# A change to a kernel

A Trainium2 kernel in raw Bass. Each change is traced through the code before it is run; then its result is given, and at the end why.

## The inputs

From the reference program:

~~~python
kernel_name = 'mk_sandwich_d2_jaxref_r4_8460d9'
~~~

The reference program's inputs, by name, type and shape:

~~~text
L0_attn_tokens: float32 [2, 1024, 512]
L0_attn_Wqg: float32 [512, 3072]
L0_attn_Wkv: float32 [512, 3072]
L0_attn_Wo: float32 [2048, 512]
L0_attn_ls_iaw: float32 [16]
L0_attn_ls_hws: float32 [16]
L0_ffn_gate_up_packed: int32 [2816, 64]
L0_ffn_gate_up_scales: float16 [4, 2816]
L0_ffn_down_packed: int32 [512, 176]
L0_ffn_down_scales: float16 [11, 512]
L1_attn_Wq: float32 [512, 512]
L1_attn_Wk: float32 [128, 512]
L1_attn_Wv: float32 [128, 512]
L1_attn_Wo: float32 [512, 512]
L1_ffn_gate_w: float32 [1408, 512]
L1_ffn_up_w: float32 [1408, 512]
L1_ffn_down_w: float32 [512, 1408]
L1_ffn_gate_s: float32 [1408]
L1_ffn_up_s: float32 [1408]
L1_ffn_down_s: float32 [512]
~~~

## The kernel

This version passes the check below. Parts that the changes do not touch are left out, as marked.

~~~python
import math
from collections import namedtuple
from contextlib import ExitStack
import concourse.bass as bass
from concourse import mybir
F32 = mybir.dt.float32
F32R = mybir.dt.float32r
BF16 = mybir.dt.bfloat16
F16 = mybir.dt.float16
I32 = mybir.dt.int32
ALU = mybir.AluOpType
ACT = mybir.ActivationFunctionType
AX = mybir.AxisListType
P = 128
B, N, D = 2, 1024, 512
NT = N // P
KD = D // P
H0, DK, DV = 16, 64, 128
HW = DK + DV
INTER = 1408
KI = INTER // P
G1, GS1, HD1 = 8, 4, 16
C1 = D + 2 * G1 * HD1
LN_EPS, RMS_EPS, NORM_EPS = 1e-5, 1e-6, 1e-12
# ... lines 25 to 30 stand in the diff
    def __enter__(self):
        return self
# ... lines 33 to 38 left out
    def part(self, name):
        p = Stage(self.nc, name)
        p.ctx, p.sems = self.ctx, self.sems
        return p
    def sb(self, name, shape, dt=F32):
        return self.ctx.enter_context(self.nc.sbuf_tensor(f"{self.name}_{name}", shape, dt))
    def ps(self, name, shape=(P, 512), dt=F32):
        return self.ctx.enter_context(self.nc.psum_tensor(f"{self.name}_{name}", list(shape), dt))
    def sem(self, name):
        s = self.ctx.enter_context(self.nc.semaphore(f"{self.name}_{name}"))
        self.sems.append(s)
        return s
class Region:
    def __init__(self, nc, base, tag, lo=0):
        self.nc, self.base, self.tag, self.at = nc, base, tag, lo
    def sb(self, name, shape, dt=F32):
        t = self.nc.alloc_sbuf_tensor_at(f"{self.tag}_{name}", shape, dt, offset=self.base + 4 * self.at)
        self.at += math.prod(shape[1:]) * {F32: 4, F32R: 4, I32: 4, F16: 2}[dt] // 4
        return t
# ... lines 58 to 60 left out
    def tensor(self, pe, t):
        pass
    def scalar(self, act, t):
        pass
    def vector(self, dve, t):
        pass
class Chain:
    def __init__(self, eng, sem):
        self.eng, self.sem, self.count, self.base = eng, sem, 0, 0
# ... lines 70 to 81 left out
    for _ in range(3):
        link(dve.scalar_tensor_tensor(out=tmp, in0=y, scalar=-0.5, in1=x, op0=ALU.mult, op1=ALU.mult))
        link(dve.tensor_tensor(tmp, tmp, y, ALU.mult))
        link(dve.scalar_tensor_tensor(out=y, in0=tmp, scalar=1.5, in1=y, op0=ALU.add, op1=ALU.mult))
# ... lines 86 to 93 left out
    for scale in COLUMN_SCALES:
        link(dve.scalar_tensor_tensor(out=tmp, in0=x, scalar=y, in1=y, op0=ALU.mult, op1=ALU.mult))
        link(dve.scalar_tensor_tensor(out=y, in0=tmp, scalar=-3 * scale * scale, in1=y, op0=ALU.add, op1=ALU.mult))
# ... lines 97 to 100 left out
    s_fill, s_ident, s_scal, s_e, s_fillm = (st.sem(n) for n in ("fill", "ident", "scal", "e", "fillm"))
# ... lines 102 to 104 left out
        def _(sp):
            for j, name in enumerate(("ls_iaw", "ls_hws")):
                sp.dma_start(raw[:, j, :], K[name].rearrange("(o h) -> o h", o=1).to_broadcast([P, H0])).then_inc(s_scal, 16)
# ... lines 108 to 120 left out
        def _(act):
            act.wait_ge(s_scal, 32)
            act.activation(K["scal"][:, 0:2, :], raw[:], ACT.Exp).then_inc(s_e, 1)
# ... lines 124 to 126 left out
            dve.tensor_copy(K["ident_r"][:], K["ident"][:])
            dve.tensor_copy(K["ident_b"][:], K["ident"][:])
# ... lines 129 to 135 left out
    SLOTS = 6
    def __init__(self, st, mem, tr_ps, K, x_in, prefetch=()):
        self.K, self.x_in, self.prefetch, self.tr_ps = K, x_in, prefetch, tr_ps
# ... lines 139 to 141 left out
        self.spare = st.sb("spare", [P, 1])
        self.s_load = [st.sem(f"load{t}") for t in range(NT)]
        self.s_stat, self.s_hat, self.s_tr, self.s_dve = st.sem("stat"), st.sem("hat"), st.sem("tr"), st.sem("dve")
        self.s_xt_hi, self.s_xt_lo, self.s_prefetch = st.sem("xt_hi"), st.sem("xt_lo"), st.sem("prefetch")
# ... lines 146 to 151 left out
        for dst, source in self.prefetch:
# ... lines 153 to 157 left out
        link = Chain(dve, self.s_dve)
        link.body(self.links)
        tiles = range(half * NT // 2, (half + 1) * NT // 2)
        cols = slice(half * NT // 2, (half + 1) * NT // 2)
# ... lines 162 to 191 left out
        xT, dst = self.K["xT"], slice(t * P, (t + 1) * P)
# ... lines 193 to 195 left out
def enter_first(nc, st, K, x_in, prefetch):
    e = EnterTokens(st, st, [st.ps(f"tr{i}") for i in range(2)], K, x_in, prefetch)
    with nc.Block() as block:
        @block.sync
        def _(sp):
            for t in range(4):
                e.load(sp, t)
            e.fetch(sp)
            for t in range(4, NT):
                e.load(sp, t)
            e.fetched(sp)
        @block.tensor
        def _(pe):
            for t in range(NT):
                e.transposes(pe, t)
        @block.scalar
        def _(act):
            e.hat(act, 0)
            e.hat(act, 1)
            for t in range(NT):
                e.xt_hi(act, t)
                if t + 2 < NT:
                    e.hat(act, t + 2)
        @block.vector
        def _(dve):
            e.moments(dve, 0)
            e.xt_lo(dve, 0)
            e.xt_lo(dve, 1)
# ... lines 224 to 230 stand in the diff
    ident, xT = K["ident"], K["xT"]
    if bufs:
        lhs, x_sb, new_sb, hat_sb, u_sb = bufs
# ... lines 234 to 241 left out
    order = [(t, c) for t in range(NT) for c in range(CH)]
    if between:
        order = [(t, c) for t in range(2) for c in range(CH - 1)] + [(t, CH - 1) for t in range(2)] + order[2 * CH:]
# ... lines 245 to 247 left out
    spare = st.sb("spare", [P, 1])
    stats, mv = st.sb("stats", [P, 2, 6]), st.sb("mv", [P, 2, 2])
    sm = [st.sb(f"sm{i}", [P, 4, 2]) for i in range(2)]
    s_load, s_store = [st.sem("load0"), st.sem("load1")], [st.sem("store0"), st.sem("store1")]
    s_u, s_new, s_stat, s_hat, s_tr = st.sem("u"), st.sem("new"), st.sem("stat"), st.sem("hat"), st.sem("tr")
    s_lhs_hi, s_lhs_lo, s_mm = st.sem("lhs_hi"), st.sem("lhs_lo"), st.sem("mm")
    s_xt_hi, s_xt_lo, s_dve = st.sem("xt_hi"), st.sem("xt_lo"), st.sem("dve")
# ... lines 255 to 363 left out
    def vector(dve):
        link = Chain(dve, s_dve)
# ... lines 366 to 393 left out
        for t in range(NT):
# ... lines 395 to 428 left out
            dve.scalar_tensor_tensor(out=u_sb[p][:], in0=y, scalar=rstd[:, 0:1], in1=x_sb[p][:], op0=ALU.mult, op1=ALU.add).then_inc(s_u, 1)
# ... lines 430 to 438 left out
            xt_lo(NT - 2)
        extra.vector(dve, NT)
# ... lines 441 to 447 stand in the diff
            (w_raw[:, :, DK + HW:2 * HW], wq[:, :, bass.ds(n * HW + DK, DV)]),
            (w_raw[:, :, DK:DK + HW], wk[:, :, bass.ds(n * HW, HW)]))
def layer0_heads(nc, st, mem, K, Wqg, Wkv, fill_ps, sim_ps, agg_ps, wo, out0):
    ident, ident_r, xT, scal, oT = K["ident"], K["ident_r"], K["xT"], K["scal"], K["oT"]
    HALF = NT // 2
# ... lines 453 to 478 left out
    s_fill, s_free = st.sem("fill"), st.sem("free")
# ... lines 480 to 483 left out
    s_hc, s_dve = st.sem("hc"), st.sem("dve")
# ... lines 485 to 636 left out
        def sums_out(n):
            act.wait_ge(s_core, NT * n + NT + 2)
            act.activation(agg[:], agg_ps[:], ACT.Copy).then_inc(s_agg, 1)
            act.wait_ge(s_agg, n + 2)
            act.activation(osc[:], agg[:], ACT.Square).then_inc(s_asq, 1)
# ... lines 642 to 718 left out
        link = Chain(dve, s_dve)
# ... lines 720 to 835 left out
    def __init__(self, st, w, src, kc, cols, bufs=4, mem=None):
        self.w, self.src, self.kc, self.BUFS = w, src, kc, bufs
        self.raw = [(mem or st).sb(f"wraw{i}", [P, cols]) for i in range(bufs)]
        self.s_raw = [st.sem(f"sw_raw{i}") for i in range(bufs)]
        self.s_hi, self.s_lo = st.sem("sw_hi"), st.sem("sw_lo")
# ... lines 841 to 870 left out
        self.val = {"gu": mem.sb("val_gu", [P, KD, 2, P])}
# ... lines 872 to 891 left out
        scale = self.sc_gu[:] if which == "gu" else self.sc_down[:]
# ... lines 893 to 899 left out
        self.down = down_t.rearrange("(k p) o -> k p o", p=P)
# ... lines 901 to 909 left out
        for dst, source in gate_up_tile(raw, self.gate, self.up, i):
# ... lines 911 to 913 left out
class GateUp:
    ITEMS = [(0, 0), (1, 0), (0, 1), (1, 1)] + [(i, c) for i in range(2, KI) for c in range(2)]
    def __init__(self, st, mem, K, W, gu_ps, hT, wd, x_ready=None, sil_mem=None, flip=0):
        self.W, self.xT, self.hT, self.wd, self.gu_ps, self.x_ready = W, K["xT"], hT, wd, gu_ps, x_ready
# ... lines 918 to 922 left out
            W.val["down"] = mem.sb("val_down", [P, D])
# ... lines 924 to 926 left out
        self.s_mm, self.s_sil, self.s_h, self.s_dve = (st.sem(x) for x in ("mm", "sil", "h", "dve"))
# ... lines 928 to 939 left out
    def sync(self, sp, begun=0):
# ... lines 941 to 963 left out
    def tensor(self, pe, begun=0):
        for n in range(begun, len(self.ITEMS)):
            self.item(pe, n)
# ... lines 967 to 1017 left out
        link = Chain(dve, self.s_dve)
        link.body(self.links)
        for before in ("gu", "down"):
# ... lines 1021 to 1071 left out
    def h_ready(self, eng, t, c):
        eng.wait_ge(self.s_h, self.ITEMS.index((KI - 1, 0 if t < NT // 2 else 1)) + 1)
# ... lines 1074 to 1082 stand in the diff
        self.x_ready(pe, t)
        for a, (lo, up) in enumerate(((0, D), (D, C1))):
            if t >= 2:
                pe.wait_ge((self.s_q, self.s_kv)[a], t - 1)
            for k in range(KD):
                if t == 0 and a == 0:
                    self.weights.ready(pe, k)
                for x, y in PAIRS:
                    mm = pe.matmul(self.ps[t % 2][a][:, 0:up - lo], self.xT[x][:, k, t * P:(t + 1) * P], self.w[y][:, k, lo:up],
                                   start=(k == 0 and (x, y) == PAIRS[0]), stop=(k == KD - 1 and (x, y) == PAIRS[-1]))
# ... lines 1093 to 1128 stand in the diff
        self.gu, self.first, self.second, self.free = gu, first, second, free
    def sync(self, sp, t):
        if t == self.first - 2:
# ... lines 1132 to 1137 left out
    def tensor(self, pe, t):
        if t == NT - 1:
            self.gu.item(pe, 0)
        if t == NT:
            self.gu.item(pe, 1, (0,))
        if t == NT + 1:
            self.gu.item(pe, 1, (1,))
    def scalar(self, act, t):
        if t == self.first:
            self.gu.hi_gu(act, 0)
        if t == self.second:
            self.gu.hi_gu(act, 1)
        if t == NT - 1:
            self.gu.silu(act, 0)
# ... lines 1152 to 1161 left out
    def __init__(self, st, hi, raw, lo, src):
        self.w, self.raw, self.src = (hi, lo), raw, src
        self.s_raw, self.s_hi, self.s_lo = [st.sem(f"wo_raw{i}") for i in range(H0)], st.sem("wo_hi"), st.sem("wo_lo")
# ... lines 1165 to 1174 left out
class EnterAhead(Extra):
    def __init__(self, e):
        self.e = e
# ... lines 1178 to 1186 left out
    def tensor(self, pe, t):
        for i in {2: (0, 1), 3: (2, 3), 6: (4, 5), 7: (6, 7)}.get(t, ()):
            self.e.transposes(pe, i)
    def scalar(self, act, t):
        for i in {2: (0, 1), 3: (2, 3), 6: (4, 5), 7: (6, 7)}.get(t, ()):
            self.e.xt_hi(act, i)
        for i in {1: (0, 1), 2: (2, 3), 5: (4, 5), 6: (6, 7)}.get(t, ()):
            self.e.hat(act, i)
    def vector(self, dve, t):
        for i in {2: (0, 1), 3: (2, 3), 6: (4, 5), 7: (6, 7)}.get(t, ()):
            self.e.xt_lo(dve, i)
        if t == 0:
# ... lines 1199 to 1230 stand in the diff
            used = min(512, (i + 1) * P - lo)
            P1.append((i, lo, max(used, 256), used))
    P2 = []
    for h in range(2):
        for k in range(4 * h + 4):
            first = max(0, k * P - h * 512)
            P2.append((h, k, min(first, 256), first))
    SLOTS, NP1 = len(P2), len(P1)
    ORDER = [(s, 0) for s in range(LAG)]
# ... lines 1240 to 1243 left out
    STEPS = len(ORDER)
    LAST = [ORDER.index((s, 1)) for s in range(SLOTS)]
    assert STEPS == PAIR * NP1
    def weigh_at(n):
        return [s for s in range(SLOTS) if LAST[s] + 3 == n]
    def fills(g):
        out = [(3, "m", g, 1, 0), (5, "m", g, 1, 1)] if g >= 0 else []
        if g >= 1:
# ... lines 1252 to 1261 stand in the diff
        AT[x[1] == "o"] += 1
# ... lines 1263 to 1479 stand in the diff
        self.w, self.weights, self.y_ps, self.tr_ps, self.u, self.gu = w, weights, y_ps, tr_ps, x_sb, gu
        self.new = [st.sb(f"new{i}", [P, D]) for i in range(2)]
        self.spare = st.sb("spare", [P, 1])
# ... lines 1483 to 1485 left out
        self.s_load, self.s_store = [st.sem(f"load{t}") for t in range(NT)], [st.sem(f"store{p}") for p in range(2)]
        self.s_ctr, self.s_chi, self.s_clo, self.s_mm = (st.sem(x) for x in ("ctr", "chi", "clo", "mm"))
        self.s_u, self.s_new, self.s_stat, self.s_hat = (st.sem(x) for x in ("u", "new", "stat", "hat"))
        self.s_tr, self.s_xt_hi, self.s_xt_lo, self.s_dve = (st.sem(x) for x in ("tr", "xt_hi", "xt_lo", "dve"))
# ... lines 1490 to 1585 left out
        link = Chain(dve, self.s_dve)
# ... lines 1587 to 1647 left out
def program(nc, T, out, stages=99):
    ctx = ExitStack()
    with ctx:
        def sb(name, shape, dt=F32):
            return ctx.enter_context(nc.sbuf_tensor(name, shape, dt))
        K = {"ident": sb("ident", [P, P]), "ident_r": sb("ident_r", [P, P], F32R), "ident_b": sb("ident_b", [P, P], BF16),
             "mask_q": sb("mask_q", [P, P], BF16), "mask_k": sb("mask_k", [P, P], BF16), "scal": sb("scal", [P, 3, H0]),
             "ls_iaw": T["ls_iaw"], "ls_hws": T["ls_hws"],
             "xT": [sb("xT_hi", [P, KD, N], F32R), sb("xT_lo", [P, KD, N], F32R)]}
        sb("tokens", [P, H0 * N])
        X = nc.sbuf_base - 4 * H0 * N
# ... lines 1659 to 1666 stand in the diff
        x0, x4 = (x.rearrange("b (t p) d -> b t p d", p=P) for x in (T["tokens"], out))
        def tile_of(x, b):
            return lambda t: x[b, t]
        for b in range(B):
            tag = "ab"[b]
            first_head = head_weights(K["w_raw"], T["Wqg"], T["Wkv"], 0)
            if b == 0:
                with Stage(nc, "ina") as st:
# ... lines 1675 to 1680 stand in the diff
                y_ps = [sim_ps[0][:, i * D:(i + 1) * D] for i in range(2)]
                tr_ps = [sim_ps[1][:, i * D:(i + 1) * D] for i in range(2)]
                gu_ps = [[x[:] for x in fill_ps], [agg_ps[:, i * NT // 2:(i + 1) * NT // 2, :].rearrange("p t d -> p (t d)") for i in range(2)]]
                st.sb("other", [P, OTHER])
                Y = nc.sbuf_base - 4 * OTHER
                def at(lo, part, base=Y):
                    return Region(nc, base, part + tag, lo)
# ... lines 1688 to 1702 left out
                W = Fp4Weights(gu_st, low, T["gu_words"], T["gu_scales"], T["down_words"], T["down_scales"], T["shift"])
                gu = GateUp(gu_st, low, K, W, gu_ps, hT, wd, lambda pe, c: pe.wait_ge(out0.s_xt_lo, (c + 1) * NT // 2), at(22528, "gu0"))
                out0 = finish_tokens(out_st, None, K, tile_of(x0, b), tile_of(mid[0], b), kc=H0, src=K["oT"], w=(wo_hi, wo_lo),
                                     y_ps=y_ps, tr_ps=tr_ps, bufs=(lhs, x_sb, new_sb, hat_sb, u_sb), chunks=((0, 8), (8, 15), (15, 16)),
                                     w_ready=wo.ready, src_ready=lambda act, t, c: heads.out_ready(act, c),
                                     between=lambda pe: heads.transposes_last(pe),
# ... lines 1709 to 1718 stand in the diff
                def first_lo(dve):
                    down.split_lo(dve, 0, 0)
                    down.split_lo(dve, 0, 1)
                with nc.Block() as block:
                    @block.sync
                    def _(sp):
                        heads.sync(sp)
                        out0.sync(sp)
                        gu.sync(sp, begun=2)
                        out0.stored(sp)
                        down.sync(sp)
                        down.stored(sp)
                    @block.tensor
                    def _(pe):
                        heads.tensor(pe)
# ... lines 1734 to 1754 stand in the diff
                y_ps, tr_ps = [out_st.ps(f"y{i}") for i in range(2)], [out_st.ps(f"tr{i}") for i in range(2)]
                wd = [down_st.sb(f"wd{i}", [P, KI, D], F32R) for i in range(2)]
# ... lines 1757 to 1764 left out
                W = PlainWeights(gu_st, T["gate1"], T["up1"], T["down1"], T["gate_s"], T["up_s"])
                hT = Region(nc, X, "gu1" + tag).sb("hT", [P, KI, N])
                gu = GateUp(gu_st, gu_st, K, W, gu_ps, hT, wd, lambda pe, c: pe.wait_ge(out1.s_xt_lo, (c + 1) * NT // 2), flip=1)
                out1 = OutTokens(out_st, K, tile_of(mid[1], b), tile_of(mid[2], b), K["ctx"], chi, clo, w, weights,
                                 [*y_ps, *gu_ps[1], *gu_ps[0]], tr_ps, x_sb, gu)
                ds, s_ds = down_st.sb("down_s", [P, D]), down_st.sem("ds")
# ... lines 1771 to 1795 left out
                    def _(pe):
                        out1.tensor(pe)
                        gu.tensor(pe, begun=2)
                        down.tensor(pe)
                    @block.scalar
                    def _(act):
                        out1.scalar(act)
                        gu.scalar(act, begun=1, last=first_hi)
                        down.scalar(act)
                    @block.vector
                    def _(dve):
                        out1.vector(dve)
                        gu.vector(dve, begun=1, last=first_lo)
                        down.vector(dve)
# ... lines 1810 to 1831 left out
    T = {k: nc.dram_tensor(f"in_{k}", arrays[k].shape, mybir.dt.from_np(arrays[k].dtype), kind="ExternalInput").ap() for k in _IN}
# ... lines 1833 to 1836 left out
~~~

## The check

Each version is built for the chip and then run in the instruction-level simulator with its race detector on. The run must end, and the outputs must be finite and agree with the reference within bounds. A version can fail by a data race, a semaphore race, a deadlock, NaN or inf, wrong values, a read of memory that it has not written, or a refusal by the build. The simulator fills memory that was never written with NaN and refuses most reads of bytes that still belong to an earlier tile.

## Change 1, to the kernel above

~~~diff
--- before.py
+++ after.py
@@ -25,6 +25,8 @@
 RSQRT_MAGIC = float(0x5F3759DF)
 OTHER = 27 * N
 PAIRS = ((0, 0), (0, 1), (1, 0))
+def place(t):
+    return (t + NT // 2) % NT
 class Stage:
     def __init__(self, nc, name):
         self.nc, self.name, self.ctx, self.sems = nc, name, ExitStack(), []
@@ -224,7 +226,7 @@
             e.moments(dve, 1)
             for t in range(2, NT):
                 e.xt_lo(dve, t)
-Finish = namedtuple("Finish", "sync stored tensor split_hi scalar split_lo vector s_xt_lo s_lhs_lo order")
+Finish = namedtuple("Finish", "sync stored tensor split_hi scalar split_lo vector s_xt_lo s_lhs_lo order s_store")
 Heads = namedtuple("Heads", "sync tensor scalar vector out_ready transposes_last")
 def finish_tokens(st, mem, K, x_in, x_out, *, kc, src, w, y_ps, tr_ps=None, norm="layer", y_scale=None, more=True, bufs=None, chunks=None,
                   weights=None, w_ready=None, src_ready=None, transpose=None, x_mem=None, hat_mem=None, extra=Extra(), between=None):
@@ -441,7 +443,7 @@
         if more:
             xt_lo(NT - 1)
         extra.vector(dve, NT + 1)
-    return Finish(sync, stored, tensor, split_hi, scalar, split_lo, vector, s_xt_lo, s_lhs_lo, order)
+    return Finish(sync, stored, tensor, split_hi, scalar, split_lo, vector, s_xt_lo, s_lhs_lo, order, s_store)
 def head_weights(w_raw, Wqg, Wkv, n):
     wq, wk = (x.rearrange("(k p) c -> p k c", p=P) for x in (Wqg, Wkv))
     return ((w_raw[:, :, 0:DK], wq[:, :, bass.ds(n * HW, DK)]),
@@ -1074,9 +1076,10 @@
     def down_ready(self, pe, k):
         pe.wait_ge(self.s_lod, k + 1)
 class QkvProjection(Extra):
-    def __init__(self, st, w_mem, raw_mem, K, src, ps, qkv, x_ready):
+    def __init__(self, st, w_mem, raw_free, K, src, ps, qkv, x_ready):
         w = [w_mem.sb(f"wqkv{i}", [P, KD, C1], F32R) for i in range(2)]
-        self.weights = SplitWeights(st, w, src.rearrange("(k p) c -> p k c", p=P), KD, C1, bufs=2, mem=raw_mem)
+        self.weights = SplitWeights(st, w, src.rearrange("(k p) c -> p k c", p=P), KD, C1, bufs=2, mem=w_mem)
+        self.raw_free = raw_free
         self.w, self.xT, self.ps, self.qkv, self.x_ready = w, K["xT"], ps, qkv, x_ready
         self.s_mm, self.s_q, self.s_kv = st.sem("mm"), st.sem("q"), st.sem("kv")
     def project(self, pe, t):
@@ -1093,36 +1096,29 @@
             mm.then_inc(self.s_mm, 1)
     def read_q(self, act, t):
         act.wait_ge(self.s_mm, 2 * t + 1)
-        act.activation(self.qkv[:, t, 0:D], self.ps[t % 2][0][:], ACT.Copy).then_inc(self.s_q, 1)
+        act.activation(self.qkv[:, place(t), 0:D], self.ps[t % 2][0][:], ACT.Copy).then_inc(self.s_q, 1)
     def read_kv(self, dve, t):
         dve.wait_ge(self.s_mm, 2 * t + 2)
-        dve.tensor_copy(self.qkv[:, t, D:C1], self.ps[t % 2][1][:, 0:C1 - D]).then_inc(self.s_kv, 1)
+        dve.tensor_copy(self.qkv[:, place(t), D:C1], self.ps[t % 2][1][:, 0:C1 - D]).then_inc(self.s_kv, 1)
     def sync(self, sp, t):
+        if t == 0:
+            self.raw_free(sp)
         if 0 <= t < KD:
             self.weights.load_one(sp, t)
+    AT = {5: (0, 1), 6: (2,), 7: (3,), NT: (4,)}
     def tensor(self, pe, t):
-        if t == NT - 1:
-            self.project(pe, 0)
-        if t == NT:
-            self.project(pe, 1)
-        if t == NT + 1:
-            for i in range(2, NT):
-                self.project(pe, i)
+        for i in self.AT.get(t, ()):
+            self.project(pe, i)
     def scalar(self, act, t):
         if 1 <= t <= KD:
             self.weights.split_hi_one(act, t - 1)
-        if t == NT:
-            self.read_q(act, 0)
-        if t == NT + 1:
-            for i in range(1, NT):
-                self.read_q(act, i)
+        for i in self.AT.get(t, ()):
+            self.read_q(act, i)
     def vector(self, dve, t):
         if 1 <= t <= KD:
             self.weights.split_lo_one(dve, t - 1)
-        if t == NT:
-            self.read_kv(dve, 0)
-        if t == NT + 1:
-            for i in range(1, NT):
+        for i in self.AT.get(t, ()):
+            if i < 4:
                 self.read_kv(dve, i)
 class GateUpAhead(Extra):
     def __init__(self, gu, first, second, free=None):
@@ -1199,32 +1195,28 @@
             self.e.moments(dve, 0)
         if t == 5:
             self.e.moments(dve, 1)
-def layer1_heads(nc, st, K):
+def layer1_heads(nc, st, mem, late, K, qkv_proj, down, fill_ps, p1_ps, p2_ps, sum_ps):
     ident, ident_r, ident_b, mask_q, mask_k = (K[x] for x in ("ident", "ident_r", "ident_b", "mask_q", "mask_k"))
     qkv, ctx = K["qkv"], K["ctx"]
     HALF, BANKS, RING, LAG, TRIPLE = NT // 2, 3, 6, 4, 3
     ROWS, MROW, PAIR = 64, 3 * HD1, 2
-    qa = [st.sb(f"qa{e}", [P, NT, PAIR, P], F32R) for e in range(2)]
-    ka = [st.sb(f"ka{e}", [P, NT, P], F32R) for e in range(2)]
-    va = [st.sb(f"va{e}", [P, NT, 32]) for e in range(2)]
-    late = K["late"]
+    ex = [[mem.sb(f"ex{c}{j}", [P, 512]) for j in range(GS1)] for c in range(RING)]
+    qa = [mem.sb(f"qa{e}", [P, NT, PAIR, P], F32R) for e in range(2)]
+    ka = [mem.sb(f"ka{e}", [P, NT, P], F32R) for e in range(2)]
+    va = [mem.sb(f"va{e}", [P, NT, 32]) for e in range(2)]
     qt = [[late.sb(f"qt{e}{p}", [P, N], F32R) for p in range(PAIR)] for e in range(TRIPLE)]
     kt = [late.sb(f"kt{e}", [P, N], F32R) for e in range(TRIPLE)]
-    ex = [[st.sb(f"ex{c}{j}", [P, 512]) for j in range(GS1)] for c in range(RING)]
-    mx = [st.sb(f"mx{p}", [P, 2, NT, 2]) for p in range(PAIR)]
-    mm_ = st.sb("m", [P, 2, NT])
-    sums = st.sb("sums", [P, N])
-    causal = st.sb("causal", [P, 512])
-    rden = st.sb("rden", [P, HALF, GS1])
-    fill_ps = st.ps("fill")
-    p1_ps = [st.ps(f"p1{i}") for i in range(BANKS)]
-    p2_ps = [st.ps(f"p2{i}") for i in range(BANKS)]
-    sum_ps = st.ps("sum")
+    mx = [mem.sb(f"mx{p}", [P, 2, NT, 2]) for p in range(PAIR)]
+    mm_ = mem.sb("m", [P, 2, NT])
+    sums = mem.sb("sums", [P, N])
+    causal = mem.sb("causal", [P, 512])
+    rden = mem.sb("rden", [P, HALF, GS1])
+    assert mem.at <= OTHER - NT * C1 and late.at <= 2 * HALF * 2 * N
     s_ka, s_qa, s_va = st.sem("ka"), st.sem("qa"), st.sem("va")
     s_fill, s_free, s_freeo = st.sem("fill"), st.sem("free"), st.sem("freeo")
     s_p1, s_max, s_mq = st.sem("p1"), st.sem("max"), st.sem("mq")
     s_p2, s_exp, s_av, s_sum = st.sem("p2"), st.sem("exp"), st.sem("av"), st.sem("sum")
-    s_dve, s_pool, s_init = st.sem("dve"), st.sem("pool"), st.sem("init")
+    s_dve, s_pool = st.sem("dve"), st.sem("pool")
     P1 = []
     for i in range(NT):
         for lo in range(0, (i + 1) * P, 512):
@@ -1252,10 +1244,13 @@
             out += [(6, "o", g - 1, 0, 0), (7, "o", g - 1, 0, 1)]
         if g + 1 < G1:
             out += [(9, "q", g + 1, 1, 0), (10, "q", g + 1, 1, 1), (20, "m", g + 1, 0, 0), (22, "m", g + 1, 0, 1)]
+        if g < 0:
+            out += [(4, "k", 0, 0, 1), (4, "q", 0, 0, 1)]
         if g + 2 < G1:
             out += [(14, "k", g + 2, 0, 0), (15, "k", g + 2, 0, 1), (17, "q", g + 2, 0, 0), (18, "q", g + 2, 0, 1)]
         return sorted(out)
-    FIRST = [(0, "k", 0, 0, 0), (0, "k", 0, 0, 1), (0, "q", 0, 0, 0), (0, "q", 0, 0, 1)]
+    FIRST = [(0, "k", 0, 0, 0), (0, "q", 0, 0, 0)]
+    EARLY = 4
     TAIL = [(0, "o", G1 - 1, 0, 0), (0, "o", G1 - 1, 0, 1)]
     FILLED, FREED, AT = {}, {}, [0, 0]
     for x in FIRST + [y for g in range(-1, G1) for y in fills(g)] + TAIL:
@@ -1263,217 +1258,242 @@
         FILLED[x[1:]] = sum(AT)
         FREED[x[1:]] = (s_freeo if x[1] == "o" else s_free, AT[x[1] == "o"])
     FILL_ORDER = sorted(FILLED, key=FILLED.get)
-    with nc.Block() as block:
-        @block.tensor
-        def _(pe):
-            pe.sem_inc(s_av, RING)
-            def fill(x):
-                _, kind, g, p, h = x
+    def tensor(pe):
+        pe.sem_inc(s_av, RING)
+        def fill(x):
+            _, kind, g, p, h = x
+            if kind == "k":
+                pe.wait_ge(s_ka, g + 2 if g else h + 1)
+            if kind == "q":
+                pe.wait_ge(s_qa, g + 2 if g else h + 1)
+            if kind == "m":
+                pe.wait_ge(s_mq, PAIR * g + p + 1)
+            if kind == "o":
+                pe.wait_ge(s_sum, 2 * g + h + 2)
+            n = FILLED[x[1:]]
+            if n > 1:
+                pe.wait_ge(*FREED[FILL_ORDER[n - 2]])
+            for t in range(HALF):
+                tile, cols = h * HALF + t, slice(t * P, (t + 1) * P)
                 if kind == "k":
-                    pe.wait_ge(s_ka, g + 1)
-                if kind == "q":
-                    pe.wait_ge(s_qa, g + 1)
-                if kind == "m":
-                    pe.wait_ge(s_mq, PAIR * g + p + 1)
-                if kind == "o":
-                    pe.wait_ge(s_sum, 2 * g + h + 2)
-                n = FILLED[x[1:]]
-                if n > 1:
-                    pe.wait_ge(*FREED[FILL_ORDER[n - 2]])
-                for t in range(HALF):
-                    tile, cols = h * HALF + t, slice(t * P, (t + 1) * P)
-                    if kind == "k":
-                        tr = pe.transpose(fill_ps[:, cols].bitcast(F32R), ka[g % 2][:, tile, :], ident_r[:])
-                    elif kind == "o":
-                        tr = pe.transpose(fill_ps[:, cols], sums[:, tile * P:(tile + 1) * P], ident[:])
-                    else:
-                        tr = pe.transpose(fill_ps[:, cols].bitcast(F32R), qa[g % 2][:, tile, p, :], ident_r[:])
-                tr.then_inc(s_fill, 1)
-            def pass1(g, p, c):
-                i, lo, n, used = P1[c]
-                if c == 0:
-                    pe.wait_ge(*FREED["q", g, p, 1])
-                for h in range(2):
-                    at = 2 * (NP1 * (PAIR * g + p) + c) + h
-                    rows = slice(ROWS * h, ROWS * h + MROW)
-                    pe.wait_ge(s_max, at + 1)
-                    mm = pe.matmul(p1_ps[at % BANKS][:, 0:n], qt[g % TRIPLE][p][rows, i * P:(i + 1) * P],
-                                   kt[g % TRIPLE][rows, lo:lo + n], start=True, stop=True)
-                    mm.then_inc(s_p1, 1)
-            def pass2(g, n):
-                s, p = ORDER[n]
-                h2, k, lo, first = P2[s]
-                diag = k * P - h2 * 512
-                if s == 0:
-                    pe.wait_ge(*FREED["m", g, p, 0])
-                if s == HALF:
-                    pe.wait_ge(*FREED["m", g, p, 1])
-                if diag >= 0:
-                    for h in range(2):
-                        at = 2 * (STEPS * g + n) + h
-                        pe.wait_ge(s_exp, at + 1)
-                        pe.matmul(p2_ps[at % BANKS][:, diag:diag + P], ident_b[:], mask_k[:], start=True, stop=False, skip_group_check=True)
+                    tr = pe.transpose(fill_ps[:, cols].bitcast(F32R), ka[g % 2][:, place(tile), :], ident_r[:])
+                elif kind == "o":
+                    tr = pe.transpose(fill_ps[:, cols], sums[:, tile * P:(tile + 1) * P], ident[:])
+                else:
+                    tr = pe.transpose(fill_ps[:, cols].bitcast(F32R), qa[g % 2][:, place(tile), p, :], ident_r[:])
+            tr.then_inc(s_fill, 1)
+        def pass1(g, p, c):
+            i, lo, n, used = P1[c]
+            if c == 0:
+                pe.wait_ge(*FREED["q", g, p, 0 if g == 0 and p == 0 else 1])
+            if c == EARLY and g == 0 and p == 0:
+                pe.wait_ge(*FREED["q", 0, 0, 1])
+            for h in range(2):
+                at = 2 * (NP1 * (PAIR * g + p) + c) + h
+                rows = slice(ROWS * h, ROWS * h + MROW)
+                pe.wait_ge(s_max, at + 1)
+                mm = pe.matmul(p1_ps[at % BANKS][:, 0:n], qt[g % TRIPLE][p][rows, i * P:(i + 1) * P],
+                               kt[g % TRIPLE][rows, lo:lo + n], start=True, stop=True)
+                mm.then_inc(s_p1, 1)
+        def pass2(g, n):
+            s, p = ORDER[n]
+            h2, k, lo, first = P2[s]
+            diag = k * P - h2 * 512
+            if s == 0:
+                pe.wait_ge(*FREED["m", g, p, 0])
+            if s == HALF:
+                pe.wait_ge(*FREED["m", g, p, 1])
+            if diag >= 0:
                 for h in range(2):
                     at = 2 * (STEPS * g + n) + h
-                    rows = slice(ROWS * h, ROWS * h + ROWS)
                     pe.wait_ge(s_exp, at + 1)
-                    pe.matmul(p2_ps[at % BANKS][:, lo:512], kt[g % TRIPLE][rows, k * P:(k + 1) * P],
-                              qt[g % TRIPLE][p][rows, h2 * 512 + lo:(h2 + 1) * 512], start=(diag < 0), stop=True,
-                              skip_group_check=True).then_inc(s_p2, 1)
-            def weigh(g, s):
-                h, k, lo, first = P2[s]
-                if k == 0:
-                    pe.wait_ge(s_sum, 2 * g + h + 1)
-                if s == 0:
-                    pe.wait_ge(s_va, g + 1)
-                pe.wait_ge(s_exp, 2 * (STEPS * g + LAST[s]) + 2 + BANKS)
-                for j in range(GS1):
-                    mm = pe.matmul(sum_ps[32 * j:32 * j + 32, first:512], va[g % 2][:, k, :],
-                                   ex[s % RING][j][:, first:512], start=(k == 0), stop=(k == 4 * h + 3))
-                mm.then_inc(s_av, 1)
-            def turn(g):
-                todo = fills(g)
-                for n in range(STEPS):
-                    for x in todo:
-                        if x[0] == n:
-                            fill(x)
-                    if g >= 0:
-                        pass2(g, n)
-                    if g + 1 < G1:
-                        pass1(g + 1, n // NP1, n % NP1)
-                    if g >= 0:
-                        for s in weigh_at(n):
-                            weigh(g, s)
-                    if g >= 1:
-                        for s in weigh_at(n + STEPS):
-                            weigh(g - 1, s)
-            for x in FIRST:
-                fill(x)
-            for g in range(-1, G1):
-                turn(g)
-            for n in range(3):
-                for s in weigh_at(n + STEPS):
-                    weigh(G1 - 1, s)
-            for x in TAIL:
-                fill(x)
-        @block.scalar
-        def _(act):
-            act.sem_inc(s_exp, BANKS)
-            act.sem_inc(s_sum, 1)
-            def read_fill(x):
-                _, kind, g, p, h = x
-                act.wait_ge(s_fill, FILLED[x[1:]])
-                cols = slice(h * 512, (h + 1) * 512)
-                dst = kt[g % TRIPLE] if kind == "k" else qt[g % TRIPLE][p]
-                act.activation(dst[:, cols], fill_ps[:], ACT.Copy).then_inc(s_free, 1)
-            def exps(g, n):
-                s, p = ORDER[n]
-                h2, k, lo, first = P2[s]
-                for h in range(2):
-                    at = 2 * (STEPS * g + n) + h
-                    act.wait_ge(s_p2, at + 1)
-                    act.wait_ge(s_av, SLOTS * g + s + 1)
-                    act.activation(ex[s % RING][2 * p + h][:, first:512], p2_ps[at % BANKS][:, first:512], ACT.Exp,
-                                   scale=HD1 ** -0.5).then_inc(s_exp, 1)
-            def sums_out(g, h):
-                act.wait_ge(s_av, SLOTS * g + (HALF if h == 0 else SLOTS) + RING)
+                    pe.matmul(p2_ps[at % BANKS][:, diag:diag + P], ident_b[:], mask_k[:], start=True, stop=False, skip_group_check=True)
+            for h in range(2):
+                at = 2 * (STEPS * g + n) + h
+                rows = slice(ROWS * h, ROWS * h + ROWS)
+                pe.wait_ge(s_exp, at + 1)
+                pe.matmul(p2_ps[at % BANKS][:, lo:512], kt[g % TRIPLE][rows, k * P:(k + 1) * P],
+                          qt[g % TRIPLE][p][rows, h2 * 512 + lo:(h2 + 1) * 512], start=(diag < 0), stop=True,
+                          skip_group_check=True).then_inc(s_p2, 1)
+        def weigh(g, s):
+            h, k, lo, first = P2[s]
+            if k == 0:
+                pe.wait_ge(s_sum, 2 * g + h + 1)
+            if s == 0:
+                pe.wait_ge(s_va, g + 2)
+            pe.wait_ge(s_exp, 2 * (STEPS * g + LAST[s]) + 2 + BANKS)
+            for j in range(GS1):
+                mm = pe.matmul(sum_ps[32 * j:32 * j + 32, first:512], va[g % 2][:, place(k), :],
+                               ex[s % RING][j][:, first:512], start=(k == 0), stop=(k == 4 * h + 3))
+            mm.then_inc(s_av, 1)
+        def turn(g):
+            todo = fills(g)
+            for n in range(STEPS):
+                for x in todo:
+                    if x[0] == n:
+                        fill(x)
+                if g >= 0:
+                    pass2(g, n)
+                if g + 1 < G1 and (g >= 0 or n >= EARLY):
+                    pass1(g + 1, n // NP1, n % NP1)
+                if g >= 0:
+                    for s in weigh_at(n):
+                        weigh(g, s)
                 if g >= 1:
-                    act.wait_ge(s_fill, FILLED["o", g - 1, 0, h])
-                act.activation(sums[:, h * 512:(h + 1) * 512], sum_ps[:], ACT.Copy).then_inc(s_sum, 1)
-            def turn(g):
-                todo = fills(g)
-                for n in range(STEPS):
-                    for x in todo:
-                        if x[0] == n and x[1] != "o":
-                            read_fill(x)
-                    if g >= 1 and n == 3:
-                        sums_out(g - 1, 1)
-                    if g >= 0 and n == LAST[HALF - 1] + 4:
-                        sums_out(g, 0)
-                    if g >= 0:
-                        exps(g, n)
-            for x in FIRST:
-                read_fill(x)
-            for g in range(-1, G1):
-                turn(g)
-            sums_out(G1 - 1, 1)
-        @block.gpsimd
-        def _(pool):
-            link = Chain(pool, s_pool)
-            def build(g):
-                if g >= 2:
-                    pool.wait_ge(s_fill, FILLED["m", g - 2, 1, 1])
-                ks = qkv[:, :, D + g * HD1:D + (g + 1) * HD1].unsqueeze(2).to_broadcast([P, NT, 2, HD1])
-                vs = qkv[:, :, D + G1 * HD1 + g * HD1:D + G1 * HD1 + (g + 1) * HD1]
-                qs = qkv[:, :, g * GS1 * HD1:(g + 1) * GS1 * HD1].rearrange("p t (j d) -> p t j d", j=GS1)
-                k2 = ka[g % 2][:].rearrange("p t (h r) -> p t h r", h=2)
-                q4 = qa[g % 2][:].rearrange("p t a (h r) -> p t (a h) r", h=2)
-                part = [slice(i * HD1, (i + 1) * HD1) for i in range(3)]
-                link(pool.tensor_copy(k2[:, :, :, part[0]], ks))
-                pool.tensor_copy(k2[:, :, :, part[2]], ks)
-                pool.tensor_tensor(k2[:, :, :, part[1]], ks, k2[:, :, :, part[0]].bitcast(F32), ALU.subtract).then_inc(s_ka, 1)
-                link(pool.tensor_copy(q4[:, :, :, part[0]], qs))
-                pool.tensor_copy(q4[:, :, :, part[1]], qs)
-                pool.tensor_tensor(q4[:, :, :, part[2]], qs, q4[:, :, :, part[0]].bitcast(F32), ALU.subtract).then_inc(s_qa, 1)
-                if g >= 2:
-                    pool.wait_ge(s_av, SLOTS * (g - 1) + RING)
-                pool.tensor_copy(va[g % 2][:, :, 0:HD1], vs).then_inc(s_va, 1)
-            pool.wait_ge(s_init, 6)
-            for g in range(G1):
-                build(g)
-        @block.vector
-        def _(dve):
-            link = Chain(dve, s_dve)
-            dve.sem_inc(s_max, BANKS)
+                    for s in weigh_at(n + STEPS):
+                        weigh(g - 1, s)
+        qkv_proj.project(pe, 5)
+        for x in FIRST:
+            fill(x)
+        pe.wait_ge(down.s_xt_lo, NT)
+        pass1(0, 0, 0)
+        pass1(0, 0, 1)
+        qkv_proj.project(pe, 6)
+        pass1(0, 0, 2)
+        pass1(0, 0, 3)
+        qkv_proj.project(pe, 7)
+        for g in range(-1, G1):
+            turn(g)
+        for n in range(3):
+            for s in weigh_at(n + STEPS):
+                weigh(G1 - 1, s)
+        for x in TAIL:
+            fill(x)
+    def scalar(act):
+        act.sem_inc(s_exp, BANKS)
+        act.sem_inc(s_sum, 1)
+        def read_fill(x):
+            _, kind, g, p, h = x
+            act.wait_ge(s_fill, FILLED[x[1:]])
+            cols = slice(h * 512, (h + 1) * 512)
+            dst = kt[g % TRIPLE] if kind == "k" else qt[g % TRIPLE][p]
+            act.activation(dst[:, cols], fill_ps[:], ACT.Copy).then_inc(s_free, 1)
+        def exps(g, n):
+            s, p = ORDER[n]
+            h2, k, lo, first = P2[s]
+            for h in range(2):
+                at = 2 * (STEPS * g + n) + h
+                act.wait_ge(s_p2, at + 1)
+                act.wait_ge(s_av, SLOTS * g + s + 1)
+                act.activation(ex[s % RING][2 * p + h][:, first:512], p2_ps[at % BANKS][:, first:512], ACT.Exp,
+                               scale=HD1 ** -0.5).then_inc(s_exp, 1)
+        def sums_out(g, h):
+            act.wait_ge(s_av, SLOTS * g + (HALF if h == 0 else SLOTS) + RING)
+            if g >= 1:
+                act.wait_ge(s_fill, FILLED["o", g - 1, 0, h])
+            act.activation(sums[:, h * 512:(h + 1) * 512], sum_ps[:], ACT.Copy).then_inc(s_sum, 1)
+        def turn(g):
+            todo = fills(g)
+            for n in range(STEPS):
+                for x in todo:
+                    if x[0] == n and x[1] != "o":
+                        read_fill(x)
+                if g >= 1 and n == 3:
+                    sums_out(g - 1, 1)
+                if g >= 0 and n == LAST[HALF - 1] + 4:
+                    sums_out(g, 0)
+                if g >= 0:
+                    exps(g, n)
+        qkv_proj.read_q(act, 5)
+        for p in range(2):
+            act.wait_ge(down.s_store[p], 16 * (NT // 2))
+        for x in FIRST:
+            read_fill(x)
+        qkv_proj.read_q(act, 6)
+        qkv_proj.read_q(act, 7)
+        for g in range(-1, G1):
+            turn(g)
+        sums_out(G1 - 1, 1)
+    def gpsimd(pool):
+        link = Chain(pool, s_pool)
+        def pads():
+            pool.wait_ge(down.s_lhs_lo, 2 * NT)
             for e in range(2):
                 spare = ka[e][:].rearrange("p t (h r) -> p t h r", h=2)
-                link(dve.memset(spare[:, :, :, MROW:ROWS].bitcast(F32), 0.0))
-                dve.memset(spare[:, :, :, MROW:MROW + 2].bitcast(F32), -1.0).then_inc(s_init, 1)
-                dve.memset(qa[e][:].rearrange("p t a (h r) -> p (t a h) r", h=2)[:, :, MROW:ROWS].bitcast(F32), 0.0).then_inc(s_init, 1)
-                link(dve.memset(va[e][:], 0.0))
-                dve.memset(va[e][:, :, HD1:HD1 + 1], 1.0).then_inc(s_init, 1)
-            for p in range(PAIR):
-                link(dve.memset(mx[p][:], -3.0e38))
-            dve.memset(causal[:, 0:512 - P], 0.0)
-            link(dve.tensor_copy(causal[:, 512 - P:512], mask_q[:]))
-            def maxima(g, p, c):
-                i, lo, n, used = P1[c]
-                for h in range(2):
-                    at = 2 * (NP1 * (PAIR * g + p) + c) + h
-                    dve.wait_ge(s_p1, at + 1)
-                    scores, best = p1_ps[at % BANKS][:, 0:used], mx[p][:, h, i, lo // 512:lo // 512 + 1]
-                    if i * P < lo + used:
-                        dve.tensor_tensor_reduce(out=scores, in0=scores, in1=causal[:, 512 - used:512], scale=1.0, scalar=-3.0e38,
-                                                 op0=ALU.add, op1=ALU.max, accum_out=best).then_inc(s_max, 1)
-                    else:
-                        dve.tensor_reduce(best, scores, AX.X, ALU.max).then_inc(s_max, 1)
-                if c == NP1 - 1:
-                    q2 = qa[g % 2][:, :, p, :].rearrange("p t (h r) -> p h t r", h=2)
-                    dve.wait_ge(s_max, 2 * NP1 * (PAIR * g + p + 1) + BANKS)
-                    link(dve.tensor_tensor(mm_[:], mx[p][:, :, :, 0], mx[p][:, :, :, 1], ALU.max))
-                    link(dve.tensor_copy(q2[:, :, :, MROW], mm_[:]))
-                    dve.tensor_tensor(q2[:, :, :, MROW + 1], mm_[:], q2[:, :, :, MROW].bitcast(F32), ALU.subtract).then_inc(s_mq, 1)
-                    dve.wait_ge(s_mq, PAIR * g + p + 1)
-            def output(x):
-                _, _, g, _, h = x
-                dve.wait_ge(s_fill, FILLED[x[1:]])
-                y = fill_ps[:].rearrange("p (t j c) -> p t j c", t=HALF, j=GS1)
-                link(dve.reciprocal(rden[:], y[:, :, :, HD1]))
-                dst = ctx[:, h * HALF:(h + 1) * HALF, g * GS1 * HD1:(g + 1) * GS1 * HD1].rearrange("p t (j d) -> p t j d", j=GS1)
-                dve.tensor_tensor(dst, y[:, :, :, 0:HD1], rden[:].unsqueeze(3).to_broadcast([P, HALF, GS1, HD1]), ALU.mult).then_inc(s_freeo, 1)
-                dve.wait_ge(s_freeo, 2 * g + h + 1)
-            def turn(g):
-                todo = fills(g)
-                for n in range(STEPS):
-                    for x in todo:
-                        if x[0] == n and x[1] == "o":
-                            output(x)
-                    if g + 1 < G1:
-                        maxima(g + 1, n // NP1, n % NP1)
-            for g in range(-1, G1):
-                turn(g)
-            for x in TAIL:
-                output(x)
+                link(pool.memset(spare[:, :, :, MROW:ROWS].bitcast(F32), 0.0))
+                link(pool.memset(spare[:, :, :, MROW:MROW + 2].bitcast(F32), -1.0))
+                link(pool.memset(qa[e][:].rearrange("p t a (h r) -> p (t a h) r", h=2)[:, :, MROW:ROWS].bitcast(F32), 0.0))
+                link(pool.memset(va[e][:], 0.0))
+                link(pool.memset(va[e][:, :, HD1:HD1 + 1], 1.0))
+        def build(g, tiles):
+            ks = qkv[:, tiles, D + g * HD1:D + (g + 1) * HD1].unsqueeze(2).to_broadcast([P, tiles.stop - tiles.start, 2, HD1])
+            vs = qkv[:, tiles, D + G1 * HD1 + g * HD1:D + G1 * HD1 + (g + 1) * HD1]
+            qs = qkv[:, tiles, g * GS1 * HD1:(g + 1) * GS1 * HD1].rearrange("p t (j d) -> p t j d", j=GS1)
+            k2 = ka[g % 2][:, tiles, :].rearrange("p t (h r) -> p t h r", h=2)
+            q4 = qa[g % 2][:, tiles].rearrange("p t a (h r) -> p t (a h) r", h=2)
+            part = [slice(i * HD1, (i + 1) * HD1) for i in range(3)]
+            link(pool.tensor_copy(k2[:, :, :, part[0]], ks))
+            pool.tensor_copy(k2[:, :, :, part[2]], ks)
+            pool.tensor_tensor(k2[:, :, :, part[1]], ks, k2[:, :, :, part[0]].bitcast(F32), ALU.subtract).then_inc(s_ka, 1)
+            link(pool.tensor_copy(q4[:, :, :, part[0]], qs))
+            pool.tensor_copy(q4[:, :, :, part[1]], qs)
+            pool.tensor_tensor(q4[:, :, :, part[2]], qs, q4[:, :, :, part[0]].bitcast(F32), ALU.subtract).then_inc(s_qa, 1)
+            if g >= 2:
+                pool.wait_ge(s_av, SLOTS * (g - 1) + RING)
+            pool.tensor_copy(va[g % 2][:, tiles, 0:HD1], vs).then_inc(s_va, 1)
+        pads()
+        for h in range(2):
+            pool.wait_ge(qkv_proj.s_q, HALF * (h + 1))
+            pool.wait_ge(qkv_proj.s_kv, HALF * (h + 1))
+            build(0, slice(HALF * (1 - h), HALF * (2 - h)))
+        for g in range(1, G1):
+            if g >= 2:
+                pool.wait_ge(s_fill, FILLED["m", g - 2, 1, 1])
+            build(g, slice(0, NT))
+    def vector(dve):
+        link = Chain(dve, s_dve)
+        dve.sem_inc(s_max, BANKS)
+        qkv_proj.read_kv(dve, 4)
+        for p in range(PAIR):
+            link(dve.memset(mx[p][:], -3.0e38))
+        dve.memset(causal[:, 0:512 - P], 0.0)
+        link(dve.tensor_copy(causal[:, 512 - P:512], mask_q[:]))
+        def maxima(g, p, c):
+            i, lo, n, used = P1[c]
+            for h in range(2):
+                at = 2 * (NP1 * (PAIR * g + p) + c) + h
+                dve.wait_ge(s_p1, at + 1)
+                scores, best = p1_ps[at % BANKS][:, 0:used], mx[p][:, h, place(i), lo // 512:lo // 512 + 1]
+                if i * P < lo + used:
+                    dve.tensor_tensor_reduce(out=scores, in0=scores, in1=causal[:, 512 - used:512], scale=1.0, scalar=-3.0e38,
+                                             op0=ALU.add, op1=ALU.max, accum_out=best).then_inc(s_max, 1)
+                else:
+                    dve.tensor_reduce(best, scores, AX.X, ALU.max).then_inc(s_max, 1)
+            if c == NP1 - 1:
+                q2 = qa[g % 2][:, :, p, :].rearrange("p t (h r) -> p h t r", h=2)
+                dve.wait_ge(s_max, 2 * NP1 * (PAIR * g + p + 1) + BANKS)
+                link(dve.tensor_tensor(mm_[:], mx[p][:, :, :, 0], mx[p][:, :, :, 1], ALU.max))
+                link(dve.tensor_copy(q2[:, :, :, MROW], mm_[:]))
+                dve.tensor_tensor(q2[:, :, :, MROW + 1], mm_[:], q2[:, :, :, MROW].bitcast(F32), ALU.subtract).then_inc(s_mq, 1)
+                dve.wait_ge(s_mq, PAIR * g + p + 1)
+        def output(x):
+            _, _, g, _, h = x
+            dve.wait_ge(s_fill, FILLED[x[1:]])
+            y = fill_ps[:].rearrange("p (t j c) -> p t j c", t=HALF, j=GS1)
+            link(dve.reciprocal(rden[:], y[:, :, :, HD1]))
+            dst = ctx[:, h * HALF:(h + 1) * HALF, g * GS1 * HD1:(g + 1) * GS1 * HD1].rearrange("p t (j d) -> p t j d", j=GS1)
+            dve.tensor_tensor(dst, y[:, :, :, 0:HD1], rden[:].unsqueeze(3).to_broadcast([P, HALF, GS1, HD1]), ALU.mult).then_inc(s_freeo, 1)
+            dve.wait_ge(s_freeo, 2 * g + h + 1)
+        def turn(g):
+            todo = fills(g)
+            for n in range(STEPS):
+                for x in todo:
+                    if x[0] == n and x[1] == "o":
+                        output(x)
+                if g + 1 < G1 and (g >= 0 or n >= EARLY):
+                    maxima(g + 1, n // NP1, n % NP1)
+        qkv_proj.read_kv(dve, 5)
+        maxima(0, 0, 0)
+        maxima(0, 0, 1)
+        qkv_proj.read_kv(dve, 6)
+        maxima(0, 0, 2)
+        maxima(0, 0, 3)
+        qkv_proj.read_kv(dve, 7)
+        for g in range(-1, G1):
+            turn(g)
+        for x in TAIL:
+            output(x)
+    return tensor, scalar, gpsimd, vector
 class OutTokens:
     def __init__(self, st, K, x_in, x_out, ctx, chi, clo, w, weights, y_ps, tr_ps, x_sb, gu):
         self.K, self.x_in, self.x_out, self.ctx, self.chi, self.clo = K, x_in, x_out, ctx, chi, clo
@@ -1659,8 +1679,8 @@
         K["oT"] = Region(nc, X, "held").sb("oT", [P, NT, H0, P])
         SPARE, LAST = KI * N, 14 * N
         K["w_raw"] = Region(nc, X, "held", LAST).sb("w_raw", [P, KD, 2 * HW])
-        late = Region(nc, X, "held")
-        K["ctx"], K["cT"] = late.sb("ctx", [P, NT, D]), late.sb("cT", [P, KD, N])
+        K["ctx"] = Region(nc, X, "held").sb("ctx", [P, NT, D])
+        LATE = 6 * N
         with Stage(nc, "const") as st:
             constants(nc, st, K)
         mid = [nc.dram_tensor(f"mid{i}", (B, N, D), F32, kind="Internal").ap().rearrange("b (t p) d -> b t p d", p=P) for i in range(3)]
@@ -1675,6 +1695,7 @@
                     enter_first(nc, st, K, tile_of(x0, 0), first_head)
             with Stage(nc, "layer0" + tag) as st:
                 heads_st, out_st, gu_st, down_st, qkv_st = (st.part(x + tag) for x in ("heads0", "out0", "gu0", "down0", "qkv1"))
+                late_st = st.part("heads1" + tag)
                 fill_ps = [heads_st.ps(f"fill{i}") for i in range(2)]
                 sim_ps = [heads_st.ps(f"sim{i}", (P, N)) for i in range(2)]
                 agg_ps = heads_st.ps("agg_ps", (P, NT, DV))
@@ -1709,10 +1730,12 @@
                                      extra=GateUpAhead(gu, 5, 6, lambda sp: sp.wait_ge(out0.s_lhs_lo, out0.order.index((4, 2)) + 1)))
                 heads = layer0_heads(nc, heads_st, at(0, "heads0"), K, T["Wqg"], T["Wkv"], fill_ps, sim_ps, agg_ps, wo, out0)
                 K["qkv"] = at(OTHER - NT * C1, "qkv1").sb("qkv", [P, NT, C1])
-                qkv = QkvProjection(qkv_st, at(0, "qkv1", X), at(23552, "qkv1"), K, T["Wqkv1"], gu_ps, K["qkv"],
+                qkv = QkvProjection(qkv_st, at(0, "qkv1", X), lambda sp: sp.wait_ge(gu.s_mm, 4 * KI), K, T["Wqkv1"], gu_ps, K["qkv"],
                                     lambda pe, t: pe.wait_ge(down.s_xt_lo, t + 1))
                 down = finish_tokens(down_st, at(low.at, "down0", X), K, tile_of(mid[0], b), tile_of(mid[1], b), kc=KI, src=hT, w=wd, norm="rms",
                                      y_ps=y_ps, tr_ps=tr_ps, w_ready=gu.down_ready, src_ready=gu.h_ready, extra=qkv)
+                late = Region(nc, X, "heads1" + tag, LATE)
+                heads1 = layer1_heads(nc, late_st, at(0, "heads1"), late, K, qkv, down, y_ps[0], [y_ps[1], *tr_ps], [*gu_ps[1], gu_ps[0][0]], gu_ps[0][1])
                 def first_hi(act):
                     down.split_hi(act, 0, 0)
                     down.split_hi(act, 0, 1)
@@ -1734,21 +1757,24 @@
                         out0.tensor(pe)
                         gu.tensor(pe, begun=2)
                         down.tensor(pe)
+                        heads1[0](pe)
                     @block.scalar
                     def _(act):
                         heads.scalar(act)
                         out0.scalar(act)
                         gu.scalar(act, begun=1, last=first_hi)
                         down.scalar(act)
+                        heads1[1](act)
                     @block.vector
                     def _(dve):
                         heads.vector(dve)
                         out0.vector(dve)
                         gu.vector(dve, begun=1, last=first_lo)
                         down.vector(dve)
-            with Stage(nc, "heads1" + tag) as st:
-                K["late"] = Region(nc, X, "heads1" + tag, late.at - KD * N)
-                layer1_heads(nc, st, K)
+                        heads1[3](dve)
+                    @block.gpsimd
+                    def _(pool):
+                        heads1[2](pool)
             with Stage(nc, "ffn1" + tag) as st:
                 out_st, gu_st, down_st = st.part("out1" + tag), st.part("gu1" + tag), st.part("down1" + tag)
                 gu_ps = [[gu_st.ps(f"gu{c}{a}") for a in range(2)] for c in range(2)]
~~~

### Trace

**Step 1. Hunks.**
- `place(t)` is `(t+4)%8`, a slot permutation. `Finish` gains `s_store`.
- `QkvProjection`: raw buffers move from Y+23552 to `w_mem` (X), gated by `raw_free`. Projections run at t = 5, 6, 7, 8, with the rest in `heads1`. `qkv` slots are permuted.
- `layer1_heads`: buffers go into Region `mem` (Y) and `late` (X+6144). PSUM is borrowed from `y_ps`, `tr_ps` and `gu_ps`. Fills, waits and pads are rewritten, with pads moved from DVE to Pool.
- `program`: `K["cT"]` and `K["late"]` go. The heads1 bodies join the layer0 block, which gains a gpsimd body.

**Step 2. Space.** `mem`: ex 6·4·512 = 12288, qa 4096 (ends 16384), ka 2048 (18432), va 512 (18944), mx 64, m 16, sums 1024, causal 512, rden 16, ending at 20576. The limit is 27648 − 8·768 = 21504, so the assert holds. `late`: 6144 + 6·1024 + 3·1024 = 15360 ≤ 16384. The weights take 2·4·768 = 6144 floats of X, exactly up to LATE, and raw takes 6144..7680. Region names do not repeat: ex/qa/ka/va/mx/m/sums/causal/rden against qt/kt.

**Step 3. The permutation.** Does every consumer use it? `read_q` and `read_kv` write `place(t)`. Fills "k", "q" and "m" read `place(tile)`, `weigh` reads `va[..., place(k), :]`, and `maxima` writes `mx[..., place(i), ...]`, which is copied slot for slot into `q2`. `sums` and `ctx` stay in token order because qt columns are in token order. All agree.

**Step 4. Build counts.** For g=0, h=0 builds slots 4..7 (tokens 0..3) after s_q, s_kv ≥ 4; h=1 builds slots 0..3 after 8. s_ka, s_qa and s_va reach 2 after g=0 and g+2 after g. The waits `g + 2 if g else h + 1` and `s_va, g + 2` match.

**Step 5. Does PE/ACT/DVE order deadlock in the prologue?** PE `project(5)` needs s_q ≥ 4 and s_kv ≥ 4, which the t=5..7 reads give. FIRST "k" needs s_ka 1. ACT does read_q(5), then waits for stores, 16·4 per parity, the total for eight tiles. Then it reads two fills, giving s_free 2, and `pass1(0,0,0)` waits FREED["q",0,0,0] = 2. PE does c=0, c=1, project(6), which needs s_q ≥ 5 and s_kv ≥ 5; read_kv(4) and read_q(4) precede. DVE does kv 4, kv 5, maxima 0 and 1, kv 6, in the same order. At c=1, h=1 (at=3) s_max ≥ 4 comes from maxima(0,0,0). project(7) needs 6 and 6: read_q(5), read_kv(5). No cycle.

**Step 6. EARLY.** P1 holds 4·1 + 4·2 = 12 chunks and STEPS is 24. Chunks 0..3 have lo=0 and n = 256, 256, 384, 512, all inside columns 0..511, so the first k and q halves suffice. Turn −1 at n=4 first fills ("k",0,0,1), then ("q",0,0,1), and ACT reads in the same sorted order. `pass1` c=4 waits FREED["q",0,0,1]. FILLED is computed from the same lists. "m" at n=20 needs s_mq 1, set after c=11 at n=11.

**Step 7. PSUM borrowing.** `fill_ps` = `y_ps[0]`: its last DVE read is tile 6's. PE's own transposes of tiles 6 and 7 wait on hats that follow that read, and they precede the fills. `p1_ps` includes the `tr_ps` banks, read by xt_hi and xt_lo; `pe.wait_ge(down.s_xt_lo, NT)` precedes `pass1`. `p2_ps` and `sum_ps` are the projection banks. Their first use in turn 0 follows FREED["m",0,0,0], which follows ACT's read_q(7) and, through s_mq, DVE's read_kv(7). The halves of `sim_ps` and `agg_ps` are 512 fp32 wide, one bank each by the Trainium skill's PSUM page, so no collision arises.

**Step 8. Pool pads.** `pool.wait_ge(down.s_lhs_lo, 2 * NT)`: `first_hi` splits (0,0) and (0,1), consistent with two chunks and a top of 16. This says hT is fully split, but not that wd's last matmuls are done. Does 12288..18944 lie in hT or wd? Together they take 2·11264 = 22528, matching the `at(22528, "gu0")` next to them. Their order is in left-out lines. If wd lies at 0, only ex touches it, and ex is written after the heads' matmuls. That fits ex being moved to the front, but it is not proved.
Pool operands are SBUF only. Each memset pair over the same bytes is linked, and the Pool cores work on their own partitions, as the GPSIMD page of the Trainium skill says.

**Step 9. X overlaps.** ctx (0..4096) lies over the projection weights. DVE's first `output` comes after read_kv(7), hence after all projections. qt/kt lie over raw and down0's buffers: ACT's first write follows s_fill, after all of down's matmuls and transposes on PE, and the store waits cover DMA reads of the stored rows. The u and x reads by DVE precede hat through the chain.
Raw at 6144..7680: the load waits gu.s_mm ≥ 44 = 22 items × 2 halves, consistent with `item(pe, 1, (0,))`. Whether down0's buffers start at or beyond 7680 depends on `low.at`, which is left out.

**Step 10. Early qkv writes.** Slots 4..7 are Y 24576..27648, clear of hT/wd (below 22528). Old raw reached 25088 and has been moved away. Slots 0 and 1 (21504..23040) are written from tile 4 on, at t=8. PE has then issued down's matmuls, and s_mm orders the write behind them.

**Step 11. Same-t reads.** ACT at t reads what PE projects at the same t. Could ACT block before producing a hat that PE needs first? `GateUpAhead` does the same at NT−1 (item 0, silu 0), and `EnterAhead` at 2 and 6, within passing code; the loop itself is unseen. At t=8, DVE's read is withheld by `if i < 4`, so xt_lo(NT−1) is not held up; ACT's read_q(4) needs only xt_lo ≥ 5 and s_q ≥ 3.

**Step 12. Removed things.** `s_init` goes together with its only wait; pads and builds are on one Pool queue with links. DVE's write of MROW reaches qa after s_qa through pass1. `K["late"]` has no printed remaining use.

**Step 13. Forecast.** No printed line gives a fault. The riskiest new accesses are Pool's pads over the old hT/wd area, closed by `pool.wait_ge(down.s_lhs_lo, 2 * NT)` if that area is hT, and the raw buffers at X 6144. A pass is expected; a data race would be the next likeliest result.

Verdict before the run: it passes the check (chance of passing: 73 in 100).

### Result

The version passed the check. It also gave the right result on a Trainium2 chip.

## Why change 1 passed

A near version failed with a data race:

~~~text
PsumBankConflict: PSUM bank conflict (core 0): PE WRITE(heads0a_sim1) and the earlier DVE READ(heads0a_sim1) both use PSUM bank 4, partitions 0-31, and nothing orders them: the earlier instruction is DVE instruction #1615 and engine PE is only synchronized with DVE instructions through #1614.
Prior Instruction I-11820 : DVE TensorTensor wait:S[down0a_xt_hi]>=7 out=[dt.float32r@xT_lo_set+768:[[4096, 128], [1024, 4], [1, 128]]] in=[dt.float32@heads0a_sim1_set:[[1024, 128], [1, 512]], dt.float32@xT_hi_set+768:[[4096, 128], [1024, 4], [1, 128]]] op=AluOpType.subtract  update:S[down0a_xt_lo]++1
[cut]
~~~

From that version to this one:

~~~diff
--- before.py
+++ after.py
@@ -1346,4 +1346,5 @@
         for x in FIRST:
             fill(x)
+        pe.wait_ge(down.s_xt_lo, NT)
         pass1(0, 0, 0)
         pass1(0, 0, 1)
~~~

One place where the change can break is the reuse of PSUM banks. `layer1_heads` receives `[y_ps[1], *tr_ps]` as `p1_ps`, and `tr_ps` is the two halves of `sim_ps[1]`, which `down` still uses to transpose its last tiles. In `pass1(0, 0, 0)` the half h=1 has at = 1, so PE writes `p1_ps[1]`, which is `tr_ps[0]`.

The near version lacks only `pe.wait_ge(down.s_xt_lo, NT)`. Its message names a DVE subtract that reads 512 columns of `heads0a_sim1` from offset 0 and writes `xT_lo` at +768, which is tile 6 (768/128). That read raises `down0a_xt_lo` to 7. Before the first `pass1`, PE has run `project(5)`, whose `x_ready` asks only for 6, so the tile 6 read is unordered. The message agrees: PE is synchronized only through #1614 and the read is #1615. The PE instruction is not named; likely it is the h=1 matmul.

The later `project(6)` and `project(7)` ask for 7 and 8, but only after `pass1` has begun writing. With NT = 8 the added wait covers tile 6 in `tr_ps[0]` and tile 7, likely in `tr_ps[1]`. The checker's message states the rule, and the Trainium skill's PSUM page likewise forbids two engines in one bank and quadrant at once.

The trace in hindsight. Step 7 decided it: it saw that `p1_ps` includes the `tr_ps` banks and closed this with `pe.wait_ge(down.s_xt_lo, NT)`, the very line whose absence made the near version fail. Step 13 ranked Pool's pads and the raw buffers at X 6144 as riskiest, while the near run failed at the `tr_ps` banks.

Steps 7, 8, 9 and 11 lean in part on left-out lines: the hat order behind `y_ps[0]`, the places of hT and wd, `low.at`, and the loop that calls the extras. The pass settles these for the simulator, and the chip run gave the right result. Step 9's and step 10's counts hold: 22 × 2 = 44, and slots 4..7 start at 21504 + 4·768 = 24576.

To carry over. When a following phase is merged into the same block and borrows PSUM banks, find the last read of each bank by the earlier phase and check that PE waits, before its first write, for that read's count or for one that can come only after that read is complete, since a wait for an earlier tile does not cover it.
